# A change to a kernel

A Trainium2 kernel in Tile for eight cores. Each change is traced through the code before it is run; then its result is given, and at the end why.

## The inputs

From the reference program:

~~~python
kernel_name = 'mk_seq_postln_d1_jaxref_r8_14a54f'
~~~

The reference program's inputs, by name, type and shape, before any split over the cores:

~~~text
L0_attn_hidden_states: bfloat16 [2, 512, 512]
L0_attn_Wq: bfloat16 [512, 4096]
L0_attn_Wk: bfloat16 [512, 1024]
L0_attn_Wv: bfloat16 [512, 1024]
L0_attn_Wo: bfloat16 [4096, 512]
L0_ffn_W_base: bfloat16 [512, 512]
L0_ffn_b_base: bfloat16 [512]
L0_ffn_W_router: bfloat16 [8, 512]
L0_ffn_b_router: bfloat16 [8]
L0_ffn_lora_A: bfloat16 [8, 512, 16]
L0_ffn_lora_B: bfloat16 [8, 16, 512]
~~~

## The kernel

This version passes the check below. Lines that stand in the diff are not repeated here, as marked.

~~~python
import concourse.bass as bass
import concourse.tile as tile
from concourse import mybir
BF = mybir.dt.bfloat16
F32 = mybir.dt.float32
ALU = mybir.AluOpType
ACT = mybir.ActivationFunctionType
AX = mybir.AxisListType
S, C, D = 512, 512, 128
SCALE = D ** -0.5
EPS = 1e-5
HG = ("core_b", "hbm")
def input_shard_spec():
    return {
        "L0_attn_hidden_states": ("core_a", None, None),
        "L0_attn_Wq": (None, HG),
        "L0_attn_Wk": (None, HG),
# ... lines 18 to 23 stand in the diff
    out = outs[0]
# ... lines 25 to 36 stand in the diff
        nc.gpsimd.memset(ident[:], 1.0)
        nc.gpsimd.affine_select(out=ident[:], in_=ident[:], pattern=[[-1, 128]], compare_op=ALU.is_equal,
                                fill=0.0, base=0, channel_multiplier=1)
        nc.scalar.preload_act_table_set("natural_log_exp_and_others")
        warm = ctile([128, 512], BF, "warm")
        nc.vector.memset(warm[:], 0.0)
        x_sb = ctile([128, 4, C], BF, "x_sb")
        x_r = x_d.rearrange("(t p) c -> p t c", p=128)
        wk = ctile([128, 4, 256], BF, "wk")
        wv = ctile([128, 4, 256], BF, "wv")
        wq = ctile([128, 4, 1024], BF, "wq")
        wq_r = ins["L0_attn_Wq"].rearrange("(t p) n -> p t n", p=128)
        for t in range(4):
            (nc.sync if t % 2 == 0 else nc.scalar).dma_start(out=x_sb[:, t:t + 1, :], in_=x_r[:, t:t + 1, :])
        ld = nc.sync.dma_start
        ld(out=wv[:], in_=ins["L0_attn_Wv"].rearrange("(t p) n -> p t n", p=128))
        ld(out=wk[:], in_=ins["L0_attn_Wk"].rearrange("(t p) n -> p t n", p=128))
        ld(out=wq[:, :, 0:256], in_=wq_r[:, :, 0:256])
        ld(out=wq[:, :, 256:512], in_=wq_r[:, :, 256:512])
        wb_n = ctile([128, 4, C], BF, "wb_n")
        ld(out=wb_n[:], in_=ins["L0_ffn_W_base"].rearrange("(t p) n -> p t n", p=128))
        ld(out=wq[:, :, 512:1024], in_=wq_r[:, :, 512:1024])
        wr_n = ctile([8, C], BF, "wr_n")
        ld(out=wr_n[:], in_=ins["L0_ffn_W_router"][:, :])
        lA = ctile([128, 4, 8, 16], BF, "lA")
        lA_d = ins["L0_ffn_lora_A"]
        for t in range(4):
            ld(out=lA[:, t], in_=lA_d[:, t * 128:(t + 1) * 128, :].rearrange("e p r -> p e r"))
        wo = ctile([128, 8, C], BF, "wo")
        ld(out=wo[:], in_=ins["L0_attn_Wo"].rearrange("(h p) n -> p h n", p=128))
        lB = ctile([128, C], BF, "lB")
        ld(out=lB[:], in_=ins["L0_ffn_lora_B"].rearrange("e r o -> (e r) o"))
        bb = ctile([128, C], BF, "bb")
        ld(out=bb[:], in_=ins["L0_ffn_b_base"][:].rearrange("(o n) -> o n", o=1).to_broadcast([128, C]))
        br = ctile([128, 8], BF, "br")
# ... lines 72 to 79 stand in the diff
        nc.gpsimd.memset(sel[:], 0.0)
        for k in range(4):
            nc.gpsimd.affine_select(out=sel[:, 96:128], in_=sel[:, 96:128], pattern=[[-64, 2], [-1, 16]],
                                    compare_op=ALU.not_equal, fill=1.0, base=-16 * k, channel_multiplier=1)
# ... lines 84 to 239 stand in the diff
                nc.vector.max(out=zs[:T], in_=z[:T])
                cum = wp.tile([128, 8], F32, name="cum")
                nc.vector.tensor_tensor_scan(out=cum[:T], data0=zs[:T], data1=zero8[:T], initial=-1.0, op0=ALU.add, op1=ALU.add)
                tau = wp.tile([128, 1], F32, name="tau")
                tj = wp.tile([128, 8], F32, name="tj")
                nc.vector.tensor_tensor_reduce(out=tj[:T], in0=cum[:T], in1=invk[:T], scale=1.0, scalar=-3.0e38,
                                               op0=ALU.mult, op1=ALU.max, accum_out=tau[:T])
# ... lines 247 to 406 stand in the diff
            nc.gpsimd.affine_select(out=mask[:], in_=mask[:], pattern=[[128, 4], [-1, S]], compare_op=ALU.is_ge,
                                    fill=-3.0e38, base=0, channel_multiplier=1)
            oT2 = ctile([128, 4, 8, 128], BF, "oT2")
# ... lines 410 to 416 stand in the diff
                    m = wp.tile([128, 4], F32, name="m")
                    nc.vector.reduce_max(out=m[:, 0:1], in_=sc[:], axis=AX.X)
                    nc.vector.tensor_scalar_mul(m[:, 1:2], m[:, 0:1], -SCALE)
# ... lines 420 to 449 stand in the diff
~~~

## The check

Each version is built for the chip and then run in the instruction-level simulator with its race detector on. The run must end, and the outputs must be finite and agree with the reference within bounds. A version can fail by a data race, a semaphore race, a deadlock, NaN or inf, wrong values, a read of memory that it has not written, or a refusal by the build. The simulator fills memory that was never written with NaN and refuses most reads of bytes that still belong to an earlier tile. Tile gives a tile its slot at its first write; tiles of one tag take their slots in the order in which the code first writes them, while other ready work may be reordered; a deadlock over slots is found when the kernel is built.

## Change 1, to the kernel above

~~~diff
--- before.py
+++ after.py
@@ -18,6 +18,22 @@
         "L0_attn_Wv": (None, HG),
         "L0_attn_Wo": (HG, None),
     }
+ORDER = """
+k.1 k.0 q.0.1 q.0.2 Q.0.1@D Q.0.2@D K.0@A q.0.0 q.0.3 C.2 K.1@D q.1.1 Q.0.0@A Q.0.3@A C.0 s.3.0.3 D.2 s.0.0.0
+c.3.0.3 s.1.0.1 s.3.0.2 c.1.0.1 c.0.0.0 s.2.0.1 Q.1.1@A C.1 s.1.0.0 e.3.0.3 s.2.0.0 s.2.0.2 e.1.0.1 q.1.0
+e.0.0.0 c.2.0.1 e.2.0.1 c.3.0.2 m.3.0.3 c.2.0.2 e.3.0.2 s.3.0.1 e.2.0.2 c.1.0.0 q.1.2 m.1.0.1 c.2.0.0 Q.1.2@A
+q.1.3 s.3.0.0 v.2 m.2.0.2 v.1 c.3.0.1 Q.1.3@D c.3.0.0 Q.1.0@A e.1.0.0 m.0.0.0 e.3.0.1 V.2@A e.3.0.0 e.2.0.0
+s.3.1.3 c.3.1.3 s.3.1.0 c.3.1.0 v.0 s.3.1.1 s.3.1.2 v.3 V.1@A c.3.1.2 b.2 V.0@A V.3@A s.1.1.0 c.3.1.1 s.2.1.2
+e.3.1.0 a.3.0.1 a.2.0.0 e.3.1.2 a.3.0.0 c.1.1.0 e.3.1.3 e.1.1.0 a.2.0.1 n.3.0.1 a.1.0.0 c.2.1.2 s.1.1.1
+m.3.1.3 n.3.0.0 B.2@A n.2.0.0 s.2.1.0 e.2.1.2 n.2.0.1 s.2.1.1 t.3.0 n.1.0.0 c.2.1.0 e.3.1.1 o.3.0@A s.0.1.0
+a.3.1.1 c.2.1.1 t.2.0 n.3.1.1 a.1.0.1 o.2.0@A e.2.1.0 a.3.1.0 e.2.1.1 C.3 m.2.1.2 n.3.1.0 c.1.1.1 w.3.0
+a.2.1.1 w.2.0 t.3.1 e.1.1.1 n.1.0.1 c.0.1.0 o.3.1@A n.2.1.1 t.1.0 e.0.1.0 a.0.0.0 m.1.1.1 a.2.1.0 n.2.1.0
+w.3.1 a.1.1.1 o.1.0@A a.1.1.0 m.0.1.0 D.1 t.2.1 a.0.0.1 C.4 D.0 p.3 n.1.1.1 a.0.1.1 n.1.1.0 x.3 w.1.0 a.0.1.0
+o.2.1@A n.0.0.0 D.4 n.0.0.1 t.1.1 n.0.1.1 w.2.1 n.0.1.0 t.0.0 o.1.1@A o.0.0@A p.2 w.1.1 t.0.1 o.0.1@A D.3 x.2
+w.0.0 at.A.0 w.0.1 ck at.A.1 sel.A.0 p.1 sel.A.1 p.0 x.1 r xt.A@A b.1 b.3 fm x.0 l B.3@A at.B.0 bn.A R@A rs.A
+ff L b.0 sel.B.0 rz.A rh.A B.1@A dg.A B.0@D hT.A sp.A fs at.B.1 sel.B.1 y.A.0 bn.B y.A.1 gm.A hw.A res.A lb.A
+xt.B@A rh.B rs.B b2.A rz.B hT.B dg.B sp.B y.B.0 y.B.1 gm.B hw.B r2.A res.B n2.A lb.B b2.B r2.B n2.B sh.A sh.B
+""".split()
 def kernel(tc, ins, outs):
     nc = tc.nc
     x_d = ins["L0_attn_hidden_states"][0]
@@ -25,12 +41,17 @@
     PSUM = bass.MemoryType.PSUM
     with (
         tc.tile_pool(name="const", bufs=1) as cp,
-        tc.tile_pool(name="pt", bufs=10) as ptp,
+        tc.tile_pool(name="pt", bufs=20) as ptp,
         tc.tile_pool(name="work", bufs=2) as wp,
-        tc.tile_pool(name="ps_s", bufs=3, space=PSUM) as ps_s,
-        tc.tile_pool(name="ps_av", bufs=1, space=PSUM) as ps_av,
-        tc.tile_pool(name="ps_mm", bufs=3, space=PSUM) as ps_mm,
+        tc.tile_pool(name="ps", bufs=8, space=PSUM) as psp,
     ):
+        def bank(shape, dt=F32):
+            return psp.tile(shape, dt, name="bank")
+        def copy(eng, out, in_):
+            if eng == "A":
+                nc.scalar.copy(out=out, in_=in_)
+            else:
+                nc.vector.tensor_copy(out=out, in_=in_)
         def ctile(shape, dt, name):
             return cp.tile(shape, dt, name=name)
         ident = ctile([128, 128], BF, "ident")
@@ -72,8 +93,6 @@
         ld(out=br[:], in_=ins["L0_ffn_b_router"][:].rearrange("(o n) -> o n", o=1).to_broadcast([128, 8]))
         avg = ctile([128, 128], BF, "avg")
         nc.vector.memset(avg[:], 1.0 / C)
-        c60 = ctile([128, 1], F32, "c60")
-        nc.vector.memset(c60[:], 60.0)
         eps = ctile([128, 1], F32, "eps")
         nc.vector.memset(eps[:], EPS)
         sel = ctile([128, 224], BF, "sel")
@@ -84,156 +103,170 @@
         v_sb = ctile([128, 4, 2, 129], BF, "v_sb")
         nc.vector.memset(v_sb[:, :, :, 128:129], 1.0)
         xT = ctile([128, 4, S], BF, "xT")
-        def x_trans(t):
-            ps = ps_mm.tile([128, 4, 128], BF, name="mm")
-            for c in range(4):
-                nc.tensor.transpose(ps[:, c], x_sb[:, t, c * 128:(c + 1) * 128], ident[:])
-            if t % 2 == 0:
-                nc.vector.tensor_copy(out=xT[:, :, t * 128:(t + 1) * 128], in_=ps[:])
-            else:
-                nc.scalar.copy(out=xT[:, :, t * 128:(t + 1) * 128], in_=ps[:])
         kT = ctile([128, 2, S], BF, "kT")
         qT = ctile([128, 2, 4, 4, 128], BF, "qT")
         oT = ctile([128, 8, 4, 128], BF, "oT")
-        r_all = ctile([128, 8, 4], F32, "r_all")
-        def k_proj(g):
-            ps = ps_mm.tile([128, S], F32, name="mm")
-            for c in range(4):
-                nc.tensor.matmul(ps[:], lhsT=wk[:, c, g * 128:(g + 1) * 128], rhs=xT[:, c, :], start=c == 0, stop=c == 3)
-            nc.vector.tensor_copy(out=kT[:, g, :], in_=ps[:])
-        def q_proj(g, h):
-            ps = ps_mm.tile([128, 4, 128], F32, name="mm")
-            hh = g * 4 + h
-            for c in range(4):
-                nc.tensor.matmul(ps[:], lhsT=wq[:, c, hh * 128:(hh + 1) * 128], rhs=xT[:, c, :], start=c == 0, stop=c == 3)
-            if g == 1 or h % 2 == 0:
-                nc.scalar.copy(out=qT[:, g, :, h, :], in_=ps[:])
-            else:
-                nc.vector.tensor_copy(out=qT[:, g, :, h, :], in_=ps[:])
-        def v_proj(t):
-            ps = ps_mm.tile([128, 2, 128], F32, name="mm")
-            for c in range(4):
-                nc.tensor.matmul(ps[:], lhsT=xT[:, c, t * 128:(t + 1) * 128], rhs=wv[:, c, :], start=c == 0, stop=c == 3)
-            nc.vector.tensor_copy(out=v_sb[:, t, :, 0:128], in_=ps[:])
-        pts = {}
-        on_act = {(3, 1, 1), (2, 1, 0), (2, 1, 1), (1, 1, 0)}
-        avs = {}
-        def s_block(i, g, j):
-            ps = ps_s.tile([128, 4, 128], F32, name="s")
-            nc.tensor.matmul(ps[:], lhsT=kT[:, g, j * 128:(j + 1) * 128], rhs=qT[:, g, i], start=True, stop=True)
-            pt = ptp.tile([128, 4, 128], BF, name="pt")
-            if (i, g, j) in on_act:
-                nc.scalar.activation(out=ps[:], in_=ps[:], func=ACT.Relu, scale=-SCALE, bias=c60[:])
-                nc.scalar.activation(out=pt[:], in_=ps[:], func=ACT.Exp, scale=-1.0, bias=c60[:])
-            else:
-                nc.vector.tensor_scalar(out=ps[:], in0=ps[:], scalar1=60.0 / SCALE, scalar2=-85.0 / SCALE, op0=ALU.min, op1=ALU.max)
-                nc.scalar.activation(out=pt[:], in_=ps[:], func=ACT.Exp, scale=SCALE)
-            if j == i:
-                nc.gpsimd.affine_select(out=pt[:], in_=pt[:], pattern=[[0, 4], [1, 128]], compare_op=ALU.is_ge,
-                                        fill=0.0, base=0, channel_multiplier=-1)
-            pts[i, g, j] = pt
-        def s_blocks(i, g):
-            return [lambda j=j: s_block(i, g, j) for j in [i] + list(range(i))]
-        def av_unit(i, g):
-            av = ps_av.tile([128, 2, 512], F32, name="av")
-            for h in range(4):
-                o = av[:, h // 2, (h % 2) * 129:(h % 2) * 129 + 129]
-                for j in range(i + 1):
-                    nc.tensor.matmul(o, lhsT=pts[i, g, j][:, h, :], rhs=v_sb[:, j, g, :], start=j == 0, stop=j == i)
-            avv = av[:, :, 0:258].rearrange("p a (b d) -> p a b d", b=2)
-            r = r_all[:, i * 2 + g, :].rearrange("p (a b) -> p a b", a=2)
-            nc.vector.reciprocal(out=r, in_=avv[:, :, :, 128])
-            o_sb = wp.tile([128, 4, 128], BF, name="o_sb")
-            nc.vector.tensor_tensor(out=o_sb[:].rearrange("p (a b) d -> p a b d", a=2), in0=avv[:, :, :, 0:128],
-                                    in1=r.unsqueeze(3).to_broadcast([128, 2, 2, 128]), op=ALU.mult)
-            avs[i, g] = o_sb
-        def t_unit(i, g):
-            o_sb = avs[i, g]
-            ps = ps_mm.tile([128, 4, 128], BF, name="mm")
-            for h in range(4):
-                nc.tensor.transpose(ps[:, h], o_sb[:, h, :], ident[:])
-            nc.scalar.copy(out=oT[:, g * 4:(g + 1) * 4, i, :], in_=ps[:])
-        wops = {}
-        def wo_mm(i, hs, src=oT):
-            if i not in wops:
-                wops[i] = ps_mm.tile([128, C], F32, name="mm")
-            for h in hs:
-                nc.tensor.matmul(wops[i][:], lhsT=src[:, h, i, :], rhs=wo[:, h, :], start=h == 0, stop=h == 7)
-            if hs[-1] == 7:
-                part = parts[i]
-                nc.vector.scalar_tensor_tensor(out=part[:], in0=x_sb[:, i, :], scalar=0.25, in1=wops[i][:], op0=ALU.mult, op1=ALU.add)
-                inc = cc.remote_dma_broadcast_einops(recv[i][:], part[:], remote_sem=cc.sems[i],
-                                                     rearrange="R (S a) f -> S (R a) f")
-                cc.wait_inc(cc.sems[i], inc, acquire=[recv[i][:]])
+        o_all = ctile([128, 4, 8, 128], BF, "o_all")
+        r_all = ctile([128, 4, 8], F32, "r_all")
         wbT = ctile([128, 4, C], BF, "wbT")
         wrT = ctile([128, 4, 8], BF, "wrT")
-        def center_rows(w, n):
-            m = wp.tile([128, 1], F32, name="wmean")
-            junk = wp.tile([128, C], BF, name="junk")
-            nc.scalar.activation(out=junk[:n], in_=w, func=ACT.Copy, scale=1.0 / C, accum_out=m[:n])
-            nc.gpsimd.tensor_scalar(out=w, in0=w, scalar1=m[:n], scalar2=None, op0=ALU.subtract)
-        for o in range(4):
-            center_rows(wb_n[:, o], 128)
-        center_rows(wr_n[:], 8)
-        def prep_lora():
-            ps = ps_mm.tile([128, 128], F32, name="mm")
-            for c in range(4):
-                nc.tensor.matmul(ps[:], lhsT=avg[:], rhs=lA[:, c].rearrange("p e r -> p (e r)"), start=c == 0, stop=c == 3)
-            lAv = lA[:].rearrange("p t e r -> p t (e r)")
-            nc.vector.tensor_tensor(out=lAv, in0=lAv, in1=ps[:].unsqueeze(1).to_broadcast([128, 4, 128]), op=ALU.subtract)
-        def prep_base(o):
-            ps = ps_mm.tile([128, 4, 128], BF, name="mm")
-            for c in range(4):
-                nc.tensor.transpose(ps[:, c], wb_n[:, o, c * 128:(c + 1) * 128], ident[:])
-            nc.scalar.copy(out=wbT[:, :, o * 128:(o + 1) * 128], in_=ps[:])
-        def prep_router():
-            ps = ps_mm.tile([128, 4, 8], BF, name="mm")
-            for c in range(4):
-                nc.tensor.transpose(ps[:, c], wr_n[:, c * 128:(c + 1) * 128], ident[0:8, 0:8])
-            nc.vector.tensor_copy(out=wrT[:], in_=ps[:])
         invk = ctile([128, 8], F32, "invk")
         for j in range(8):
             nc.gpsimd.memset(invk[:, j:j + 1], 1.0 / (j + 1))
         zero8 = ctile([128, 8], F32, "zero8")
         nc.gpsimd.memset(zero8[:], 0.0)
+        ones_c = ctile([128, 1], BF, "ones_c")
+        nc.gpsimd.memset(ones_c[:], 1.0)
+        parts = [ctile([128, C], BF, f"part{i}") for i in range(4)]
+        recv = [ctile([128, C], BF, f"recv{i}") for i in range(4)]
+        phases = {"A": [3, 2], "B": [1, 0]}
+        gath = {f: ctile([64, 8, C], BF, f"gath{f}") for f in phases}
+        flags = ctile([1, 32], BF, "flags")
+        every = ctile([1, 8, 32], BF, "every")
+        anybad = ctile([1, 1], mybir.dt.int32, "anybad")
+        bad = ctile([128, 32], BF, "bad")
+        P = {}
+        def x_trans(t):
+            ps = bank([128, 4, 128], BF)
+            for c in range(4):
+                nc.tensor.transpose(ps[:, c], x_sb[:, t, c * 128:(c + 1) * 128], ident[:])
+            copy("DA"[t % 2], xT[:, :, t * 128:(t + 1) * 128], ps[:])
+        def v_mm(t):
+            ps = P["v", t] = bank([128, 2, 128])
+            for c in range(4):
+                nc.tensor.matmul(ps[:], lhsT=xT[:, c, t * 128:(t + 1) * 128], rhs=wv[:, c, :], start=c == 0, stop=c == 3)
+        def v_copy(t, eng):
+            copy(eng, v_sb[:, t, :, 0:128], P["v", t][:])
+        def k_mm(g):
+            ps = P["k", g] = bank([128, S])
+            for c in range(4):
+                nc.tensor.matmul(ps[:], lhsT=wk[:, c, g * 128:(g + 1) * 128], rhs=xT[:, c, :], start=c == 0, stop=c == 3)
+        def k_copy(g, eng):
+            copy(eng, kT[:, g, :], P["k", g][:])
+        def q_mm(g, h):
+            ps = P["q", g, h] = bank([128, 4, 128])
+            hh = g * 4 + h
+            for c in range(4):
+                nc.tensor.matmul(ps[:], lhsT=wq[:, c, hh * 128:(hh + 1) * 128], rhs=xT[:, c, :], start=c == 0, stop=c == 3)
+        def q_copy(g, h, eng):
+            copy(eng, qT[:, g, :, h, :], P["q", g, h][:])
+        def s_mm(i, g, j):
+            ps = P["s", i, g, j] = bank([128, 4, 128])
+            nc.tensor.matmul(ps[:], lhsT=kT[:, g, j * 128:(j + 1) * 128], rhs=qT[:, g, i], start=True, stop=True)
+        def s_clamp(i, g, j):
+            ps = P["s", i, g, j]
+            nc.vector.tensor_scalar(out=ps[:], in0=ps[:], scalar1=60.0 / SCALE, scalar2=-85.0 / SCALE, op0=ALU.min, op1=ALU.max)
+        def s_exp(i, g, j):
+            pt = P["p", i, g, j] = ptp.tile([128, 4, 128], BF, name="pt")
+            nc.scalar.activation(out=pt[:], in_=P["s", i, g, j][:], func=ACT.Exp, scale=SCALE)
+        def s_mask(i, g, j):
+            pt = P["p", i, g, j]
+            nc.gpsimd.affine_select(out=pt[:], in_=pt[:], pattern=[[0, 4], [1, 128]], compare_op=ALU.is_ge,
+                                    fill=0.0, base=0, channel_multiplier=-1)
+        def av_mm(i, g, p):
+            av = P["a", i, g, p] = bank([128, 2, 129])
+            for h in range(2):
+                for j in range(i + 1):
+                    nc.tensor.matmul(av[:, h], lhsT=P["p", i, g, j][:, p * 2 + h, :], rhs=v_sb[:, j, g, :], start=j == 0, stop=j == i)
+        def av_norm(i, g, p):
+            av, h = P["a", i, g, p], g * 4 + p * 2
+            r = r_all[:, i, h:h + 2]
+            nc.vector.reciprocal(out=r, in_=av[:, :, 128])
+            nc.vector.tensor_tensor(out=o_all[:, i, h:h + 2, :], in0=av[:, :, 0:128],
+                                    in1=r.unsqueeze(2).to_broadcast([128, 2, 128]), op=ALU.mult)
+        def o_trans(i, g):
+            ps = P["t", i, g] = bank([128, 4, 128], BF)
+            for h in range(4):
+                nc.tensor.transpose(ps[:, h], o_all[:, i, g * 4 + h, :], ident[:])
+        def o_copy(i, g, eng):
+            copy(eng, oT[:, g * 4:(g + 1) * 4, i, :], P["t", i, g][:])
+        def wo_mm(i, half, src=oT):
+            if half == 0:
+                P["w", i] = bank([128, C])
+            for h in range(half * 4, half * 4 + 4):
+                nc.tensor.matmul(P["w", i][:], lhsT=src[:, h, i, :], rhs=wo[:, h, :], start=h == 0, stop=h == 7)
+        def wo_part(i):
+            nc.vector.scalar_tensor_tensor(out=parts[i][:], in0=x_sb[:, i, :], scalar=0.25, in1=P["w", i][:], op0=ALU.mult, op1=ALU.add)
+        def wo_send(i):
+            inc = cc.remote_dma_broadcast_einops(recv[i][:], parts[i][:], remote_sem=cc.sems[i], rearrange="R (S a) f -> S (R a) f")
+            cc.wait_inc(cc.sems[i], inc, acquire=[recv[i][:]])
+        def w_rows(o):
+            return (wb_n[:, o], 128) if o < 4 else (wr_n[:], 8)
+        def w_mean(o):
+            w, n = w_rows(o)
+            m = P["m", o] = ctile([128, 1], F32, f"wmean{o}")
+            junk = wp.tile([128, C], BF, name="junk")
+            nc.scalar.activation(out=junk[:n], in_=w, func=ACT.Copy, scale=1.0 / C, accum_out=m[:n])
+        def w_center(o):
+            w, n = w_rows(o)
+            nc.vector.tensor_scalar(out=w, in0=w, scalar1=P["m", o][:n], scalar2=None, op0=ALU.subtract)
+        def base_mm(o):
+            ps = P["b", o] = bank([128, 4, 128], BF)
+            for c in range(4):
+                nc.tensor.transpose(ps[:, c], wb_n[:, o, c * 128:(c + 1) * 128], ident[:])
+        def base_copy(o, eng):
+            copy(eng, wbT[:, :, o * 128:(o + 1) * 128], P["b", o][:])
+        def lora_mm():
+            ps = P["l"] = bank([128, 128])
+            for c in range(4):
+                nc.tensor.matmul(ps[:], lhsT=avg[:], rhs=lA[:, c].rearrange("p e r -> p (e r)"), start=c == 0, stop=c == 3)
+        def lora_center():
+            lAv = lA[:].rearrange("p t e r -> p t (e r)")
+            nc.vector.tensor_tensor(out=lAv, in0=lAv, in1=P["l"][:].unsqueeze(1).to_broadcast([128, 4, 128]), op=ALU.subtract)
+        def router_mm():
+            ps = P["r"] = bank([128, 4, 8], BF)
+            for c in range(4):
+                nc.tensor.transpose(ps[:, c], wr_n[:, c * 128:(c + 1) * 128], ident[0:8, 0:8])
+        def router_copy(eng):
+            copy(eng, wrT[:], P["r"][:])
         class Ffn:
             def __init__(self, qs, gath, sem):
                 self.qs, self.gath, self.sem = qs, gath, sem
-                self.T = 32 * len(self.qs)
+                self.T = 32 * len(qs)
             def sel_mm(self, s):
                 if s == 0:
-                    self.ps = ps_mm.tile([128, C], F32, name="mm")
+                    self.ps = bank([128, C])
                 T, lo = self.T, 96 - 32 * s
                 nc.tensor.matmul(self.ps[:T], lhsT=sel[:, lo:lo + T], rhs=recv[self.qs[s]][:], start=s == 0, stop=s == len(self.qs) - 1)
-            def trans(self):
+            def at_mm(self, s):
+                if s == 0:
+                    self.pt = bank([128, 4, 128])
+                for c in range(4):
+                    nc.tensor.matmul(self.pt[:, c, s * 32:s * 32 + 32], lhsT=recv[self.qs[s]][:, c * 128:(c + 1) * 128],
+                                     rhs=sel[:, 96:128], start=True, stop=True)
+            def xt_copy(self, eng):
+                self.xt = wp.tile([128, 4, 128], BF, name="xt")
+                copy(eng, self.xt[:, :, 0:self.T], self.pt[:, :, 0:self.T])
+            def stats(self):
                 T = self.T
-                pt = ps_mm.tile([128, 4, 128], F32, name="mm")
-                for s, qi in enumerate(self.qs):
-                    for c in range(4):
-                        nc.tensor.matmul(pt[:, c, s * 32:s * 32 + 32], lhsT=recv[qi][:, c * 128:(c + 1) * 128], rhs=sel[:, 96:128], start=True, stop=True)
-                self.xt = xt = wp.tile([128, 4, 128], BF, name="xt")
-                nc.scalar.copy(out=xt[:, :, 0:T], in_=pt[:, :, 0:T])
                 st = wp.tile([128, 6], F32, name="st")
                 nc.vector.bn_stats(out=st[:T], in_=self.ps[:T])
-                mv = wp.tile([128, 2], F32, name="mv")
+                self.mv = mv = wp.tile([128, 2], F32, name="mv")
                 nc.vector.bn_aggr(out=mv[:T], in_=st[:T])
+            def rstd(self):
+                T, mv = self.T, self.mv
                 self.r3 = r3 = wp.tile([128, 4], F32, name="r3")
                 nc.scalar.activation(out=r3[:T, 0:1], in_=mv[:T, 1:2], func=ACT.Ln, bias=eps[:T])
                 nc.scalar.activation(out=r3[:T, 1:2], in_=r3[:T, 0:1], func=ACT.Exp, scale=-0.5)
                 nc.scalar.activation(out=r3[:T, 2:3], in_=r3[:T, 0:1], func=ACT.Exp, scale=0.5)
+            def diag(self):
+                T, r3 = self.T, self.r3
                 self.dg = dg = wp.tile([128, 128], BF, name="dg")
-                nc.gpsimd.tensor_scalar(out=r3[:T, 3:4], in0=mv[:T, 1:2], scalar1=EPS, scalar2=EPS, op0=ALU.add, op1=ALU.mult)
+                nc.gpsimd.tensor_scalar(out=r3[:T, 3:4], in0=self.mv[:T, 1:2], scalar1=EPS, scalar2=EPS, op0=ALU.add, op1=ALU.mult)
                 nc.gpsimd.tensor_scalar(out=dg[:T, :T], in0=ident[:T, :T], scalar1=r3[:T, 2:3], scalar2=None, op0=ALU.mult)
-            def router(self):
-                T, xt = self.T, self.xt
-                pz = ps_s.tile([128, 8], F32, name="s")
+            def rz_mm(self):
+                self.pz = pz = bank([128, 8])
                 for c in range(4):
-                    nc.tensor.matmul(pz[:T], lhsT=xt[:, c, 0:T], rhs=wrT[:, c, :], start=c == 0, stop=c == 3)
-                ph = ps_s.tile([128, 128], F32, name="s")
+                    nc.tensor.matmul(pz[:self.T], lhsT=self.xt[:, c, 0:self.T], rhs=wrT[:, c, :], start=c == 0, stop=c == 3)
+            def rh_mm(self):
+                self.ph = ph = bank([128, 128])
                 for c in range(4):
-                    nc.tensor.matmul(ph[:, 0:T], lhsT=lA[:, c].rearrange("p e r -> p (e r)"), rhs=xt[:, c, 0:T], start=c == 0, stop=c == 3)
-                self.hT = hT = wp.tile([128, 128], F32, name="hT")
-                nc.scalar.copy(out=hT[:, 0:T], in_=ph[:, 0:T])
+                    nc.tensor.matmul(ph[:, 0:self.T], lhsT=lA[:, c].rearrange("p e r -> p (e r)"), rhs=self.xt[:, c, 0:self.T], start=c == 0, stop=c == 3)
+            def h_copy(self):
+                self.hT = wp.tile([128, 128], F32, name="hT")
+                nc.scalar.copy(out=self.hT[:, 0:self.T], in_=self.ph[:, 0:self.T])
+            def sparse(self):
+                T, pz = self.T, self.pz
                 z = wp.tile([128, 8], F32, name="z")
                 nc.vector.scalar_tensor_tensor(out=z[:T], in0=pz[:T], scalar=self.r3[:T, 1:2], in1=br[:T], op0=ALU.mult, op1=ALU.add)
                 zs = wp.tile([128, 8], F32, name="zs")
@@ -247,160 +280,99 @@
                 self.we = we = wp.tile([128, 8, 16], BF, name="we")
                 nc.vector.tensor_scalar(out=we[:T], in0=z[:T].unsqueeze(2).to_broadcast([T, 8, 16]), scalar1=tau[:T], scalar2=0.0,
                                         op0=ALU.subtract, op1=ALU.max)
-            def y_mm(self, cs):
-                T, xt = self.T, self.xt
-                if cs[0] == 0:
-                    self.py = ps_mm.tile([128, C], F32, name="mm")
-                for c in cs:
-                    nc.tensor.matmul(self.py[:T], lhsT=xt[:, c, 0:T], rhs=wbT[:, c, :], start=c == 0, stop=False)
+            def y_mm(self, half):
+                if half == 0:
+                    self.py = bank([128, C])
+                for c in range(half * 2, half * 2 + 2):
+                    nc.tensor.matmul(self.py[:self.T], lhsT=self.xt[:, c, 0:self.T], rhs=wbT[:, c, :], start=c == 0, stop=False)
             def resid_mm(self):
                 T, xt, py = self.T, self.xt, self.py
                 for c in range(4):
                     nc.tensor.matmul(py[:T, c * 128:(c + 1) * 128], lhsT=xt[:, c, 0:T], rhs=ident[:], start=False, stop=False)
                 nc.tensor.matmul(py[:T], lhsT=self.dg[:T, :T], rhs=bb[:T], start=False, stop=False)
+            def gate_mm(self):
+                T = self.T
+                self.pw = bank([128, 128])
+                nc.tensor.matmul(self.pw[:, 0:T], lhsT=self.we[:T].rearrange("p e r -> p (e r)"), rhs=ident[:T, :T], start=True, stop=True)
             def gate(self):
                 T = self.T
-                pw = ps_s.tile([128, 128], F32, name="s")
-                nc.tensor.matmul(pw[:, 0:T], lhsT=self.we[:T].rearrange("p e r -> p (e r)"), rhs=ident[:T, :T], start=True, stop=True)
-                self.hw = hw = wp.tile([128, 128], BF, name="hw")
-                nc.vector.tensor_tensor(out=hw[:, 0:T], in0=self.hT[:, 0:T], in1=pw[:, 0:T], op=ALU.mult)
-            def finish(self, store):
-                T, q, gath = self.T, self.qs, self.gath
-                py = self.py
-                nc.tensor.matmul(py[:T], lhsT=self.hw[:, 0:T], rhs=lB[:], start=False, stop=True)
+                self.hw = wp.tile([128, 128], BF, name="hw")
+                nc.vector.tensor_tensor(out=self.hw[:, 0:T], in0=self.hT[:, 0:T], in1=self.pw[:, 0:T], op=ALU.mult)
+            def lora_mm(self):
+                nc.tensor.matmul(self.py[:self.T], lhsT=self.hw[:, 0:self.T], rhs=lB[:], start=False, stop=True)
+            def stats2(self):
+                T, py = self.T, self.py
                 st = wp.tile([128, 6], F32, name="st")
                 nc.vector.bn_stats(out=st[:T], in_=py[:T])
-                mv = wp.tile([128, 2], F32, name="mv")
+                self.mv2 = mv = wp.tile([128, 2], F32, name="mv2")
                 nc.vector.bn_aggr(out=mv[:T], in_=st[:T])
-                rs = wp.tile([128, 1], F32, name="rs")
-                nc.scalar.activation(out=rs[:T], in_=mv[:T, 1:2], func=ACT.Ln, bias=self.r3[:T, 3:4])
+            def rstd2(self):
+                T = self.T
+                self.rs = rs = wp.tile([128, 1], F32, name="rs")
+                nc.scalar.activation(out=rs[:T], in_=self.mv2[:T, 1:2], func=ACT.Ln, bias=self.r3[:T, 3:4])
                 nc.scalar.activation(out=rs[:T], in_=rs[:T], func=ACT.Exp, scale=-0.5)
-                yo = wp.tile([128, C], BF, name="yo")
+            def norm2(self):
+                T, mv, rs, py = self.T, self.mv2, self.rs, self.py
+                self.yo = yo = wp.tile([128, C], BF, name="yo")
                 nc.vector.tensor_scalar(out=yo[:T], in0=py[:T], scalar1=mv[:T, 0:1], scalar2=rs[:T], op0=ALU.subtract, op1=ALU.mult)
+            def share(self):
+                T, gath, yo = self.T, self.gath, self.yo
                 inc = cc.remote_dma_broadcast_einops(gath[:], yo[:T], remote_sem=cc.sems[self.sem], repeat="R p f -> S p R f")
                 cc.wait_inc(cc.sems[self.sem], inc, acquire=[gath[:]])
-                for s, qi in enumerate(q):
+            def put(self, store):
+                gath = self.gath
+                for s, qi in enumerate(self.qs):
                     for b in range(2):
                         p0 = s * 32 + b * 16
                         store[b].dma_start(out=out[b, qi * 128:(qi + 1) * 128, :].rearrange("(r a) f -> a r f", r=8),
                                       in_=gath[p0:p0 + 16])
-        parts = [ctile([128, C], BF, f"part{i}") for i in range(4)]
-        recv = {i: ctile([128, C], BF, f"recv{i}") for i in range(4)}
-        phases = [[3, 2], [1, 0]]
-        gath = [ctile([32 * len(q), 8, C], BF, f"gath{k}") for k, q in enumerate(phases)]
-        flags = ctile([1, 32], BF, "flags")
-        every = ctile([1, 8, 32], BF, "every")
-        anybad = ctile([1, 1], mybir.dt.int32, "anybad")
-        ones_c = ctile([128, 1], BF, "ones_c")
-        nc.gpsimd.memset(ones_c[:], 1.0)
         def check_sums():
             rr = r_all[:].rearrange("p a b -> p (a b)")
             lim = ctile([128, 32], F32, "lim")
             nc.vector.tensor_scalar(out=lim[:], in0=rr, scalar1=1e-20, scalar2=1e20, op0=ALU.max, op1=ALU.min)
-            bad = ctile([128, 32], BF, "bad")
             nc.vector.tensor_tensor(out=bad[:], in0=lim[:], in1=rr, op=ALU.not_equal)
-            return bad
-        def share_flags(bad):
-            ps = ps_s.tile([1, 32], F32, name="s")
-            nc.tensor.matmul(ps[:], lhsT=ones_c[:], rhs=bad[:], start=True, stop=True)
-            nc.vector.tensor_copy(out=flags[:], in_=ps[:])
+        def flag_mm():
+            P["f"] = bank([1, 32])
+            nc.tensor.matmul(P["f"][:], lhsT=ones_c[:], rhs=bad[:], start=True, stop=True)
+        def flag_copy():
+            nc.vector.tensor_copy(out=flags[:], in_=P["f"][:])
+        def flag_send():
             inc = cc.remote_dma_broadcast_einops(every[:], flags[:], remote_sem=cc.sems[6], repeat="R p f -> S p R f")
             cc.wait_inc(cc.sems[6], inc, acquire=[every[:]])
-            nc.vector.tensor_reduce(out=anybad[:], in_=every[:], axis=AX.XY, op=ALU.max)
+        ffn = {f: Ffn(qs, gath[f], 4 + k) for k, (f, qs) in enumerate(phases.items())}
+        steps = {
+            "v": v_mm, "V": v_copy, "k": k_mm, "K": k_copy, "q": q_mm, "Q": q_copy,
+            "s": s_mm, "c": s_clamp, "e": s_exp, "m": s_mask, "a": av_mm, "n": av_norm, "t": o_trans, "o": o_copy,
+            "w": wo_mm, "p": wo_part, "x": wo_send,
+            "C": w_mean, "D": w_center, "b": base_mm, "B": base_copy, "l": lora_mm, "L": lora_center, "r": router_mm, "R": router_copy,
+            "ck": check_sums, "fm": flag_mm, "ff": flag_copy, "fs": flag_send,
+        }
+        for name, method in {"sel": "sel_mm", "at": "at_mm", "xt": "xt_copy", "bn": "stats", "rs": "rstd", "dg": "diag", "rz": "rz_mm",
+                             "rh": "rh_mm", "hT": "h_copy", "sp": "sparse", "y": "y_mm", "res": "resid_mm", "gm": "gate_mm", "hw": "gate",
+                             "lb": "lora_mm", "b2": "stats2", "r2": "rstd2", "n2": "norm2", "sh": "share"}.items():
+            steps[name] = lambda f, *a, method=method: getattr(ffn[f], method)(*a)
+        def step(token):
+            token, _, eng = token.partition("@")
+            name, *args = token.split(".")
+            steps[name](*(int(a) if a.isdigit() else a for a in args), *([eng] if eng else []))
+        ET = mybir.EngineType
         with (
-            tc.collective(replica_groups=[list(range(8))], shared_outs=[*(recv[i][:] for i in range(4)), *(g[:] for g in gath), every[:]],
+            tc.collective(replica_groups=[list(range(8))], shared_outs=[*(r[:] for r in recv), *(g[:] for g in gath.values()), every[:]],
                           sems=7) as cc,
-            tc.manual_schedule(engines={mybir.EngineType.PE}),
+            tc.manual_schedule(engines={ET.PE, ET.Activation, ET.DVE, ET.Pool, ET.SP}),
         ):
-            wps = ps_s.tile([128, 512], F32, name="s")
+            wps = bank([128, 512])
             for n in range(6):
                 nc.tensor.matmul(wps[:], lhsT=warm[:, 0:128], rhs=warm[:], start=True, stop=True)
             for t in range(4):
                 x_trans(t)
-            for t in range(4):
-                v_proj(t)
-            k_proj(0)
-            for h in range(4):
-                q_proj(0, h)
-            A, B, Cc, Dd = s_blocks(3, 0), s_blocks(2, 0), s_blocks(3, 1), s_blocks(2, 1)
-            A[0](); A[1]()
-            k_proj(1)
-            A[2]()
-            q_proj(1, 0)
-            A[3]()
-            B[0]()
-            q_proj(1, 1)
-            B[1]()
-            B[2]()
-            q_proj(1, 2)
-            av_unit(3, 0)
-            q_proj(1, 3)
-            t_unit(3, 0)
-            av_unit(2, 0)
-            prep_lora()
-            Cc[0]()
-            prep_base(0)
-            Cc[1]()
-            prep_base(1)
-            t_unit(2, 0)
-            Cc[2]()
-            prep_base(2)
-            prep_base(3)
-            prep_router()
-            Cc[3]()
-            wo_mm(3, [0, 1])
-            Dd[0]()
-            wo_mm(3, [2, 3])
-            Dd[1]()
-            Dd[2]()
-            wo_mm(2, [0, 1, 2, 3])
-            av_unit(3, 1)
-            s_block(1, 0, 1)
-            s_block(1, 0, 0)
-            FA = Ffn(phases[0], gath[0], 4)
-            FB = Ffn(phases[1], gath[1], 5)
-            t_unit(3, 1)
-            av_unit(2, 1)
-            s_block(1, 1, 1)
-            wo_mm(3, [4, 5, 6, 7])
-            t_unit(2, 1)
-            s_block(1, 1, 0)
-            av_unit(1, 0)
-            s_block(0, 0, 0)
-            wo_mm(2, [4, 5, 6, 7])
-            t_unit(1, 0)
-            s_block(0, 1, 0)
-            av_unit(1, 1)
-            wo_mm(1, [0, 1, 2, 3])
-            t_unit(1, 1)
-            FA.sel_mm(0)
-            av_unit(0, 0)
-            wo_mm(1, [4, 5, 6, 7])
-            t_unit(0, 0)
-            av_unit(0, 1)
-            FA.sel_mm(1)
-            FA.trans()
-            wo_mm(0, [0, 1, 2, 3])
-            t_unit(0, 1)
-            bad = check_sums()
-            FA.router()
-            wo_mm(0, [4, 5, 6, 7])
-            FA.y_mm(range(4))
-            FA.gate()
-            FA.resid_mm()
-            share_flags(bad)
-            FA.finish((nc.sync, nc.scalar))
-            with tc.high_priority():
-                FB.sel_mm(0)
-                FB.sel_mm(1)
-                FB.trans()
-                FB.router()
-                FB.y_mm([0, 1])
-                FB.gate()
-                FB.y_mm([2, 3])
-                FB.resid_mm()
-                FB.finish((nc.sync, nc.scalar))
-        flag = nc.values_load(anybad[0:1, 0:1], min_val=0, max_val=128)
+            for token in ORDER:
+                step(token)
+            nc.vector.tensor_reduce(out=anybad[:], in_=every[:], axis=AX.XY, op=ALU.max)
+            for token in ORDER:
+                if token[:2] == "sh":
+                    ffn[token[3]].put((nc.sync, nc.scalar))
+        flag = nc.values_load(anybad[0:1, 0:1], skip_runtime_bounds_check_because="only compared with 0")
         with tc.If(flag > 0, preferred_fallthrough_block=False):
             mask = ctile([128, 4, S], F32, "mask")
             nc.gpsimd.memset(mask[:], 0.0)
@@ -410,7 +382,7 @@
             with tc.For_i(0, 4, 1) as i:
                 for hh in range(8):
                     g, h = hh // 4, hh % 4
-                    ps = ps_s.tile([128, S], F32, name="s")
+                    ps = bank([128, S])
                     nc.tensor.matmul(ps[:], lhsT=qT[:, g, bass.ds(i, 1), h, :], rhs=kT[:, g, :], start=True, stop=True)
                     sc = wp.tile([128, S], F32, name="sc")
                     nc.vector.tensor_tensor(out=sc[:], in0=ps[:], in1=mask[:, bass.ds(i, 1), :], op=ALU.add)
@@ -420,30 +392,28 @@
                     p = wp.tile([128, S], BF, name="p")
                     nc.scalar.activation(out=p[:], in_=sc[:], func=ACT.Exp, scale=SCALE, bias=m[:, 1:2], accum_out=m[:, 2:3])
                     nc.vector.reciprocal(out=m[:, 3:4], in_=m[:, 2:3])
-                    pp = ps_mm.tile([128, 4, 128], BF, name="mm")
+                    pp = bank([128, 4, 128], BF)
                     for j in range(4):
                         nc.tensor.transpose(pp[:, j], p[:, j * 128:(j + 1) * 128], ident[:])
                     pT = ptp.tile([128, 4, 128], BF, name="pt")
                     nc.scalar.copy(out=pT[:], in_=pp[:])
-                    av = ps_mm.tile([128, 128], F32, name="mm")
+                    av = bank([128, 128])
                     for j in range(4):
                         nc.tensor.matmul(av[:], lhsT=pT[:, j], rhs=v_sb[:, j, g, 0:128], start=j == 0, stop=j == 3)
                     o = wp.tile([128, 128], BF, name="o_fb")
                     nc.vector.tensor_scalar_mul(o[:], av[:], m[:, 3:4])
-                    po = ps_mm.tile([128, 128], BF, name="mm")
+                    po = bank([128, 128], BF)
                     nc.tensor.transpose(po[:], o[:], ident[:])
                     nc.vector.tensor_copy(out=oT2[:, bass.ds(i, 1), hh, :], in_=po[:])
             gath2 = ctile([128, 8, C], BF, "gath2")
-            wops.clear()
-            with tc.collective(replica_groups=[list(range(8))], shared_outs=[*(recv[i][:] for i in range(4)), gath2[:]], sems=5) as cc:
+            with tc.collective(replica_groups=[list(range(8))], shared_outs=[*(r[:] for r in recv), gath2[:]], sems=5) as cc:
+                ffn["F"] = Ffn([3, 2, 1, 0], gath2, 4)
                 for i in range(4):
-                    wo_mm(i, range(8), oT2[:].rearrange("p i h q -> p h i q"))
-                F = Ffn([3, 2, 1, 0], gath2, 4)
-                for s in range(4):
-                    F.sel_mm(s)
-                F.trans()
-                F.router()
-                F.y_mm(range(4))
-                F.gate()
-                F.resid_mm()
-                F.finish((nc.gpsimd, nc.gpsimd))
+                    for half in range(2):
+                        wo_mm(i, half, oT2[:].rearrange("p i h q -> p h i q"))
+                    wo_part(i)
+                    wo_send(i)
+                for token in ("sel.F.0 sel.F.1 sel.F.2 sel.F.3 at.F.0 at.F.1 at.F.2 at.F.3 xt.F@A bn.F rs.F dg.F rz.F rh.F hT.F sp.F "
+                              "y.F.0 y.F.1 res.F gm.F hw.F lb.F b2.F r2.F n2.F sh.F").split():
+                    step(token)
+                ffn["F"].put((nc.gpsimd, nc.gpsimd))
~~~

### Trace

1. Hunks in order.
- ORDER: a token list that fixes one program order.
- Pools: `pt` goes from 10 to 20 slots. Three PSUM pools become `ps` with 8 slots and one tag, `bank`. `copy` picks ACT or DVE.
- `c60` is removed.
- The large hunk splits each block into single steps (`s_mm`, `s_clamp`, `s_exp`, `s_mask`, and so on). It adds `o_all`, makes `r_all` [128,4,8], moves centring to VectorE and splits the Ffn methods.
- Next come `steps`, a manual schedule on five engines, and the `anybad` reduction and output stores at the end.
- `values_load` loses its bounds and takes a skip argument.
- The fallback uses `bank` and drives Ffn "F" by tokens.

2. PSUM size. The largest shapes, [128,4,128] F32 and [128,512] F32, are 2048 bytes, one bank. `av` is 2*129*4 = 1032 bytes. Eight slots give 16 KiB, the whole PSUM, and no other PSUM pool remains. The Trainium skill's PSUM page gives 8 banks of 2 KiB per partition, so the pool fits exactly.

3. Can the 8 slots deadlock? A bank is first written on PE in ORDER and freed by its last accessor. It suffices that the live count in ORDER never passes 8.
- Line 1: k.1, k.0, q.0.1, q.0.2 make 4. After the copies and q.0.0, q.0.3 it is 3; it ends at 3 (q11, s303, s000).
- Line 2: peaks at 7 at s.2.0.2 and again at q.1.0.
- Line 3: falls to 4 (s100, s200, q10, s301).
- Line 4: q.1.3, s.3.0.0, v.2, v.1 bring it to 8. Then Q.1.3, Q.1.0, three exps and V.2 bring it down to 1 (v1) after e.2.0.0.
- Line 5: peaks at 7 (v1, s313, s310, v0, s311, s312, v3) and ends at 7 with s212.
- Line 6: e.3.1.0 gives 6; a.3.0.1 and a.2.0.0 make 8. e.3.1.2 frees one, a.3.0.0 makes 8. e.3.1.3 and e.1.1.0 leave 6, a.2.0.1 makes 7, n.3.0.1 6, a.1.0.0 7, s.1.1.1 8.
- Line 7: n.3.0.0, B.2, n.2.0.0 come before s.2.1.0, so 6; it ends at 4.
- Lines 8 to 11: at most 7 (t.3.1, a.0.0.1, a.0.1.0), ending at 1 (w1).
- Lines 12 to 14: at most 6 (psA, r, b1, b3, f, l; later atB, b0, psB, rz, rh with b1), ending with py.

The count never asks for a ninth bank. Every release is an instruction earlier in ORDER, and each engine keeps that same order, so no cycle forms.

4. Is anything read before its writer in ORDER?
- s.3.0.3 follows K.0 and Q.0.0 to Q.0.3. s.3.1.3 follows K.1 and Q.1.0 to Q.1.3.
- The 20 clamps each precede their exp. For the tight pairs, c.2.0.1 stands directly before e.2.0.1, and c.3.1.1 in line 5 precedes e.3.1.1 in line 7.
- All eight diagonal masks precede their uses: m.3.0.3 before a.3.0.1, m.2.1.2 before a.2.1.1, m.1.1.1 before a.1.1.1, m.0.1.0 before a.0.1.1.
- V.2, V.1, V.0, V.3 are all done before a.3.0.1.
- t.2.0 follows n.2.0.0 and n.2.0.1; t.1.1 follows n.1.1.1 and n.1.1.0; t.0.1 follows n.0.1.1 and n.0.1.0.
- w.3.0 follows o.3.0, w.3.1 follows o.3.1, w.2.1 follows o.2.1, w.1.0 follows o.1.0, w.0.1 follows o.0.1.

The 16 `a` and 16 `n` tokens are all present, so `ck` reads a complete `r_all`.

5. The later half.
- D.2 precedes b.2, D.1 precedes b.1, D.3 precedes b.3, D.0 precedes b.0, D.4 precedes r. Each D follows its C.
- l precedes L, and L precedes rh.A. R precedes rz.A.
- B.2, B.3, B.1, B.0 all precede y.A.0, which reads every column of `wbT`.
- rs.A precedes dg.A and sp.A; gm.A follows sp.A; hw.A follows hT.A; res.A and lb.A precede b2.A.
- B repeats this: xt.B, rh.B, rs.B, rz.B, hT.B, dg.B, sp.B, y.B, gm.B, hw.B, res.B, lb.B.

r2 reads `r3[:, 3:4]` from `diag`, which is earlier in both phases. Every read finds its writer.

6. Received data. at.A.0 reads recv[3] after x.3; at.A.1 and sel.A.1 read recv[2] after x.2. at.B.0 and sel.B.0 read recv[1] after x.1, and at.B.1 recv[0] after x.0. Each `wo_send` ends with `cc.wait_inc(..., acquire=[recv[i][:]])`. `every` is reduced after fs, `gath` stored after sh. Semaphore indices are 0 to 3, 4, 5 and 6 against `sems=7`; the fallback uses 0 to 4 against 5. Could the waits block cores on one another? All cores run the same order with each send before its wait, so each wait has its sender ahead of it.

7. Accumulation. Does a `start=True` erase another group? asks about open groups: a `start=True` in the same bank and quadrant clears the bits of a group that is still open. `av_mm` finishes h=0 before h=1 starts, and clearing touches bits, not data, as the Trainium skill's PSUM page states. `at_mm` columns are single non-accumulating matmuls. `py` has one start at c==0; the second half, residuals and lora add where the bits are set. The interleaved `w` halves sit in separate banks.

8. Operands. `w_center` on VectorE has bf16 SBUF data and an F32 [n,1] scalar. `av_norm`, `gate`, `wo_part` and `lora_center` each have one PSUM input. GpSimd touches only pt, `mv`, `r3`, `dg` and `ident`, all SBUF. In `av_norm`, `av[:, :, 128]` is [128,2] and matches `r_all[:, i, h:h+2]`; `o_all` takes [128,2,128]. Legal throughout.

9. Other slots. There are 8+6+4+2 = 20 pt tiles for 20 slots, all released before the fallback. Work tags have 2 slots; A and B hold one each of xt, r3, mv, dg, hT, we, hw, mv2, rs, yo. `st` is first written in the order bn.A, bn.B, b2.A, b2.B and each dies at its `bn_aggr`. SBUF grows by about 10 KiB of pt and 8 KiB of `o_all` less `o_sb`; the large tiles come to some 160 KiB, far under the limit.

10. Dispatch. "xt.A@A" becomes `xt_copy("A")` on ffn["A"]; "R@A" becomes `router_copy("A")`; "sh.A"[3] is "A". `method=method` binds per entry. `cc` and `ffn["F"]` are resolved at call time, so the fallback uses its own. `c60` has no user left, as the `on_act` branch is gone.

11. `skip_runtime_bounds_check_because=` and the five-engine manual schedule rest on the builder. `flag` serves only `flag > 0`, and the reduction writes `anybad` before the load.

12. Weighing. No fault was found. The riskiest new access is the eighth bank, at v.1 and a.3.0.0; it closes because Q.1.3@D and e.3.1.3 stand before the next first write. Remaining doubt lies in the builder's handling of the full manual schedule. The forecast is a pass.

Verdict before the run: it passes the check (chance of passing: 81 in 100).

### Result

The version passed the check.

## Why change 1 passed

A near version deadlocked:

~~~text
concourse.bass_interp.DeadlockException: Deadlock detected!
Tile wmean_573 (needed by I-575, InstActivation from kernel.py::200) is waiting for a slot of tag 'wmean' (without tag= or offset=, a tile's tag is its name) of pool 'work' (bufs=2); all of that tag's slots are held by wmean_479, wmean_560.
If the tiles on a line above must be live at the same time, raise bufs= for their tag or give some of them another tag.
Core 0, ins I-590, InstTensorCopy from kernel.py::53 deadlocked waiting for instruction I-575, InstActivation from kernel.py::200 to start in instruction I-590
[cut]
~~~

From that version to this one:

~~~diff
--- before.py
+++ after.py
@@ -20,19 +20,18 @@
     }
 ORDER = """
-k.1 k.0 q.0.0 q.0.1 q.0.2 Q.0.1@D Q.0.0@A q.0.3 Q.0.2@D Q.0.3@D q.1.1 K.0@A s.3.0.1 K.1@A Q.1.1@A s.3.0.3
-c.3.0.1 s.2.0.2 C.1 s.3.0.2 c.2.0.2 s.2.0.0 e.3.0.1 c.2.0.0 s.2.0.1 e.2.0.2 c.3.0.3 e.2.0.0 e.3.0.3 q.1.0
-Q.1.0@A s.0.0.0 c.3.0.2 s.1.0.1 c.0.0.0 q.1.3 e.3.0.2 Q.1.3@A D.1 c.2.0.1 q.1.2 m.2.0.2 e.0.0.0 s.1.0.0
-Q.1.2@A s.3.0.0 c.1.0.1 e.1.0.1 v.0 c.1.0.0 s.3.1.3 v.1 V.0@A e.1.0.0 m.1.0.1 s.3.1.2 v.2 s.1.1.1 m.3.0.3
-V.1@A e.2.0.1 c.3.0.0 a.1.0.0 a.1.0.1 s.2.1.2 c.3.1.3 e.3.0.0 c.3.1.2 V.2@A e.3.1.3 c.1.1.1 n.1.0.1 n.1.0.0
-v.3 s.0.1.0 a.2.0.0 s.3.1.1 V.3@A c.0.1.0 t.1.0 c.3.1.1 e.1.1.1 s.3.1.0 m.0.0.0 c.3.1.0 e.3.1.2 o.1.0@A
-e.3.1.1 e.0.1.0 a.3.0.0 s.2.1.1 n.2.0.0 a.2.0.1 a.3.0.1 s.2.1.0 n.2.0.1 n.3.0.1 m.3.1.3 s.1.1.0 m.0.1.0
-e.3.1.0 c.2.1.0 t.2.0 C.2 C.3 e.2.1.0 a.3.1.0 c.2.1.2 c.2.1.1 c.1.1.0 o.2.0@A e.2.1.2 w.1.0 a.3.1.1 n.3.0.0
-n.3.1.0 w.2.0 m.1.1.1 n.3.1.1 e.2.1.1 a.0.1.1 e.1.1.0 m.2.1.2 a.2.1.0 t.3.0 a.2.1.1 n.2.1.0 n.2.1.1 o.3.0@A
-C.4 a.1.1.1 t.3.1 C.0 a.0.0.1 w.3.0 n.0.1.1 n.0.0.1 n.1.1.1 o.3.1@A a.1.1.0 t.2.1 a.0.1.0 o.2.1@A a.0.0.0
-n.1.1.0 D.3 w.3.1 t.1.1 n.0.1.0 n.0.0.0 w.2.1 p.3 p.2 t.0.1 D.2 o.1.1@A D.4 t.0.0 o.0.0@A o.0.1@D w.1.1 w.0.0
-w.0.1 D.0 x.3 b.3 x.2 at.A.0 at.A.1 p.1 b.2 ck l sel.A.0 b.0 sel.A.1 b.1 p.0 xt.A@D L x.1 B.3@A r B.0@A B.1@D
-bn.A x.0 at.B.0 fm sel.B.0 B.2@A at.B.1 R@D ff sel.B.1 xt.B@A rs.A rh.A rz.A y.A.0 bn.B rz.B hT.A rs.B dg.B
-sp.A sp.B y.B.0 dg.A rh.B y.B.1 gm.B hT.B fs hw.B res.B lb.B b2.B gm.A y.A.1 res.A hw.A r2.B lb.A n2.B b2.A
-r2.A n2.A sh.B sh.A
+k.1 k.0 q.0.1 q.0.2 Q.0.1@D Q.0.2@D K.0@A q.0.0 q.0.3 C.2 K.1@D q.1.1 Q.0.0@A Q.0.3@A C.0 s.3.0.3 D.2 s.0.0.0
+c.3.0.3 s.1.0.1 s.3.0.2 c.1.0.1 c.0.0.0 s.2.0.1 Q.1.1@A C.1 s.1.0.0 e.3.0.3 s.2.0.0 s.2.0.2 e.1.0.1 q.1.0
+e.0.0.0 c.2.0.1 e.2.0.1 c.3.0.2 m.3.0.3 c.2.0.2 e.3.0.2 s.3.0.1 e.2.0.2 c.1.0.0 q.1.2 m.1.0.1 c.2.0.0 Q.1.2@A
+q.1.3 s.3.0.0 v.2 m.2.0.2 v.1 c.3.0.1 Q.1.3@D c.3.0.0 Q.1.0@A e.1.0.0 m.0.0.0 e.3.0.1 V.2@A e.3.0.0 e.2.0.0
+s.3.1.3 c.3.1.3 s.3.1.0 c.3.1.0 v.0 s.3.1.1 s.3.1.2 v.3 V.1@A c.3.1.2 b.2 V.0@A V.3@A s.1.1.0 c.3.1.1 s.2.1.2
+e.3.1.0 a.3.0.1 a.2.0.0 e.3.1.2 a.3.0.0 c.1.1.0 e.3.1.3 e.1.1.0 a.2.0.1 n.3.0.1 a.1.0.0 c.2.1.2 s.1.1.1
+m.3.1.3 n.3.0.0 B.2@A n.2.0.0 s.2.1.0 e.2.1.2 n.2.0.1 s.2.1.1 t.3.0 n.1.0.0 c.2.1.0 e.3.1.1 o.3.0@A s.0.1.0
+a.3.1.1 c.2.1.1 t.2.0 n.3.1.1 a.1.0.1 o.2.0@A e.2.1.0 a.3.1.0 e.2.1.1 C.3 m.2.1.2 n.3.1.0 c.1.1.1 w.3.0
+a.2.1.1 w.2.0 t.3.1 e.1.1.1 n.1.0.1 c.0.1.0 o.3.1@A n.2.1.1 t.1.0 e.0.1.0 a.0.0.0 m.1.1.1 a.2.1.0 n.2.1.0
+w.3.1 a.1.1.1 o.1.0@A a.1.1.0 m.0.1.0 D.1 t.2.1 a.0.0.1 C.4 D.0 p.3 n.1.1.1 a.0.1.1 n.1.1.0 x.3 w.1.0 a.0.1.0
+o.2.1@A n.0.0.0 D.4 n.0.0.1 t.1.1 n.0.1.1 w.2.1 n.0.1.0 t.0.0 o.1.1@A o.0.0@A p.2 w.1.1 t.0.1 o.0.1@A D.3 x.2
+w.0.0 at.A.0 w.0.1 ck at.A.1 sel.A.0 p.1 sel.A.1 p.0 x.1 r xt.A@A b.1 b.3 fm x.0 l B.3@A at.B.0 bn.A R@A rs.A
+ff L b.0 sel.B.0 rz.A rh.A B.1@A dg.A B.0@D hT.A sp.A fs at.B.1 sel.B.1 y.A.0 bn.B y.A.1 gm.A hw.A res.A lb.A
+xt.B@A rh.B rs.B b2.A rz.B hT.B dg.B sp.B y.B.0 y.B.1 gm.B hw.B r2.A res.B n2.A lb.B b2.B r2.B n2.B sh.A sh.B
 """.split()
 def kernel(tc, ins, outs):
@@ -196,5 +195,5 @@
         def w_mean(o):
             w, n = w_rows(o)
-            m = P["m", o] = wp.tile([128, 1], F32, name="wmean")
+            m = P["m", o] = ctile([128, 1], F32, f"wmean{o}")
             junk = wp.tile([128, C], BF, name="junk")
             nc.scalar.activation(out=junk[:n], in_=w, func=ACT.Copy, scale=1.0 / C, accum_out=m[:n])
~~~

The likeliest break was a cycle over tile slots, because one fixed order drives five engines. `w_mean` makes all five means while `w_center` uses each later: `C.2 C.0` precede `D.2`, and `C.1`, `C.3` precede `D.1`. The line that rules this wait out under any order is `m = P["m", o] = ctile([128, 1], F32, f"wmean{o}")`: five names, five tags, so no mean waits for a slot.

The near version used `wp.tile(..., name="wmean")` with `bufs=2`. Its order has `C.2 C.3`, then `C.4`, `C.0`. Counting one id per tile and per instruction from token to token, wmean_479 is `C.2`, wmean_560 `C.4` and wmean_573 `C.0`: `D.3` freed a slot for `C.4`, but `D.2` and `D.4`, which would free the two held slots, stand behind `p.3`. `p.3` needs `w.3.1`, which needs `o.3.1@A`, queued on ScalarE behind `C.0`; by the same count that copy is I-590, which the message shows waiting for I-575.

The rule that follows is that at least one of a tag's slots must be freed by work that does not depend on the waiter. The 8 banks meet it too: ORDER never holds more than 8 live. ORDER changed as well, with `D.2` and `D.0` now ahead of `p.3`; whether it alone would pass with two slots is not run. The earlier passing kernel centred each row set right after its mean.

On a chip. No chip run of this version is shown, and a pass in the simulator leaves that open.

The trace in hindsight. The forecast was right. Step 3 decided most of it: its bank counts recount to peaks of 7, 8, 7 and 8 in lines 2, 4, 5 and 6, with 4 left after line 7. One slip there: "three exps and V.2 bring it down to 1" should say four, namely e.1.0.0, e.3.0.1, e.3.0.0 and e.2.0.0; the end value stands. Step 8 is wrong that GpSimd touches only pt, `mv`, `r3`, `dg` and `ident`: it also writes `sel`, `invk`, `zero8`, `ones_c` and, in the fallback, `mask`; all are in SBUF, so its conclusion stands. Step 9 walked the `work` tags and did not say that the means now lie in `const` with a slot each, the point on which the near version died. Step 12 names two places where the eighth bank is taken; by step 3's own counts there are four, `v.1`, `a.2.0.0`, `a.3.0.0` and `s.1.1.1`. Step 9's SBUF total is an estimate. Step 11 left the builder's manual schedule and the `values_load` argument open; the pass settles that both are accepted here.

To carry over. When a fixed order moves a tile's producer away from its consumer, count the live tiles of every tag, small work tiles included, and check that at least one release does not depend on the instruction that waits for the slot.
